# A change to a kernel

A Trainium2 kernel in Tile for eight cores. Each change is traced through the code before it is run; then its result is given, and at the end why.

## The inputs

From the reference program:

~~~python
kernel_name = 'mk_adaln_d1_jaxref_r8_7ec6e3'
~~~

The reference program's inputs, by name, type and shape, before any split over the cores:

~~~text
L0_attn_hidden_states: bfloat16 [4, 1024, 256]
L0_attn_W_qkv: bfloat16 [256, 8192]
L0_attn_W_z: bfloat16 [256, 4096]
L0_attn_W_b: bfloat16 [256, 32]
L0_attn_W_a: bfloat16 [256, 32]
L0_attn_conv_w: bfloat16 [8192, 4]
L0_attn_conv_b: bfloat16 [8192]
L0_attn_dt_bias: bfloat16 [32]
L0_attn_A_log: bfloat16 [32]
L0_attn_norm_gamma: bfloat16 [128]
L0_attn_W_out: bfloat16 [4096, 256]
L0_ffn_w_gate_up: bfloat16 [2048, 256]
L0_ffn_w_down: bfloat16 [256, 1024]
L0_c: bfloat16 [4, 256]
L0_wmod: bfloat16 [256, 1536]
~~~

## The kernel

This version passes the check below.

~~~python
import concourse.bass as bass
from concourse import mybir
from concourse.libnrt import PhysicalAddress
from concourse.kernels.custom_comms.operand import DstId, remote_transfer
from concourse.kernels.custom_comms.subchip_allgather import NODE, plan
BF = mybir.dt.bfloat16
F32 = mybir.dt.float32
A = mybir.AluOpType
F = mybir.ActivationFunctionType
BIG = 30000.0
NH = 16
NC = 8
def input_shard_spec():
    b = ("core_a", "core_b")
    return {
        "L0_attn_hidden_states": (b, None, None),
        "L0_c": (b, None),
        "L0_attn_W_z": (None, "hbm"),
        "L0_attn_W_b": (None, "hbm"),
        "L0_attn_W_a": (None, "hbm"),
        "L0_attn_W_out": ("hbm", None),
        "L0_attn_dt_bias": ("hbm",),
        "L0_attn_A_log": ("hbm",),
    }
def kernel(tc, ins, outs):
    nc = tc.nc
    V, S, G, T, D = nc.vector, nc.scalar, nc.gpsimd, nc.tensor, nc.sync
    half = nc.sync.partition_id() % 2
    x_d, c_d = ins["L0_attn_hidden_states"], ins["L0_c"]
    wqkv, cw, cb = ins["L0_attn_W_qkv"], ins["L0_attn_conv_w"], ins["L0_attn_conv_b"]
    part_d = nc.dram_tensor("part_d", [1024, 256], BF)
    import contextlib
    with contextlib.ExitStack() as es:
        pool = lambda name, bufs=1, **k: es.enter_context(tc.tile_pool(name=name, bufs=bufs, **k))
        cp = pool("const")
        dr = pool("dr", 1, space=bass.MemoryType.DRAM)
        drp = pool("drp", 2, space=bass.MemoryType.DRAM)
        ps = pool("ps", 2, space=bass.MemoryType.PSUM)
        PSN = {"x": 3, "b": 2, "y": 2}
        def psum(tag, dt=F32, cols=512):
            return ps.tile([128, cols], dt, name=tag, tag=tag, bufs=PSN[tag])
        nwp = pool("nw")
        I32 = mybir.dt.int32
        def rsqrt(out, x, n, tag="f"):
            t = nwp.tile([128, 32], I32, name="nw_t" + tag, bufs=1)
            u = nwp.tile([128, 32], F32, name="nw_u" + tag, bufs=1)
            V.tensor_scalar(t[:, 0:n], x.bitcast(I32), 1, None, A.logical_shift_right)
            V.tensor_scalar(t[:, 0:n], t[:, 0:n], -1.0, 1597463007.0, A.mult, A.add)
            y = t[:, 0:n].bitcast(F32)
            for it in range(3):
                V.tensor_tensor(u[:, 0:n], y, y, A.mult)
                V.scalar_tensor_tensor(u[:, 0:n], u[:, 0:n], -0.5, x, A.mult, A.mult)
                V.scalar_tensor_tensor(out if it == 2 else y, u[:, 0:n], 1.5, y, A.add, A.mult)
        def weave(*items):
            live = [[g, float(n), 0, bg] for g, n, bg in [(i + (False,))[:3] for i in items]]
            while any(not l[3] for l in live):
                l = min(live, key=lambda l: (l[2] + 1) / l[1])
                try:
                    next(l[0])
                    l[2] += 1
                except StopIteration:
                    live.remove(l)
        def chain(*gens):
            for g in gens:
                yield from g
        ident = cp.tile([128, 128], BF, name="ident")
        ident_f = cp.tile([128, 128], F32, name="ident_f")
        ones_b = cp.tile([128, 128], BF, name="ones_b")
        mask_big = cp.tile([128, 128], BF, name="mask_big")
        cbv = cp.tile([128, 128], BF, name="cbv")
        onehot = lambda c: ident[:, c:c + 1].to_broadcast([128, 128])
        TT = [cp.tile([128, NH, 128], BF, name=f"TT{i}") for i in range(2)]
        WS = [cp.tile([128, NH, 128], BF, name="W0")] * 2
        mask16 = cp.tile([128, 4, 16], BF, name="mask16")
        Y0 = [cp.tile([128, 8, 4, 32], BF, name=f"Y0_{i}") for i in range(2)]
        Yd = [cp.tile([128, 576], BF, name=f"Yd_{i}") for i in range(2)]
        Y2d = cp.tile([128, 576], BF, name="Y2d")
        rnP = cp.tile([128, 128], F32, name="rnP")
        rstP = cp.tile([128, 128], F32, name="rstP")
        ssb = ps.tile([128, 512], F32, name="ssb", tag="ss", bufs=1)
        d2s = [dr.tile([2, 64, 32, 32], BF, name=f"d2_{i}") for i in range(2)]
        e_d = [dr.tile([128, NH, 128], BF, name=f"e_d{n}") for n in range(NC)]
        cT = cp.tile([128, 2], BF, name="cT")
        wqk = cp.tile([128, 2, 2048], BF, name="wqk")
        wv = cp.tile([128, 2, 2048], BF, name="wv")
        wz = cp.tile([128, 2, 2048], BF, name="wz")
        wout = cp.tile([128, NH, 256], BF, name="wout")
        cwf = cp.tile([128, 32, 4], F32, name="cwf")
        cbqf = cp.tile([128, 16], F32, name="cbqf")
        hT = cp.tile([128, 2, 1027], BF, name="hT")
        modc = cp.tile([128, 4, 2], F32, name="modc")
        gbB = cp.tile([128, 256], BF, name="gbB")
        gaB = cp.tile([128, 256], F32, name="gaB")
        tails = cp.tile([128, 32, 3], BF, name="tails")
        diag = cp.tile([128, 64, 128], BF, name="diag")
        diagv = cp.tile([128, 64, 128], BF, name="diagv")
        gamC = cp.tile([128, 128], F32, name="gamC")
        dj = cp.tile([128, 128], BF, name="dj")
        neG = cp.tile([128, 128], F32, name="neG")
        rows_d = dr.tile([128, 4, 2, 128], BF, name="rows_d")
        expg_d = dr.tile([128, 128], BF, name="expg_d")
        es2 = es
        stg = es2.enter_context(tc.tile_pool(name="stg", bufs=2))
        QK, VT, AT, PT, RQ, D2, OG, OB = {}, {}, {}, {}, {}, {}, {}, {}
        def proj_raw(w, t, t0, s):
            cp_ = V.tensor_copy if s == 0 and w is wv else S.copy
            dst = stg.tile([128, 2, 259], BF, name="raw", bufs=4)
            pr = psum("y")
            for j in range(2):
                for k in range(2):
                    T.matmul(pr[:, 256 * j:256 * j + 256], lhsT=w[:, k, (t + j) * 128:(t + j) * 128 + 128],
                             rhs=hT[:, k, 3 + s * 256:3 + s * 256 + 256], start=(k == 0), stop=(k == 1))
            tl = tails[:, t0 + t:t0 + t + 2, :]
            cp_(dst[:, :, 0:3], tl)
            cp_(dst[:, :, 3:259], pr[:].rearrange("p (a b) -> p a b", a=2))
            if s < 3:
                cp_(tl, pr[:].rearrange("p (a b) -> p a b", a=2)[:, :, 253:256])
            return dst
        def proj_qk(s, gt=None):
            qk = stg.tile([128, 16, 256], BF, name="qk", bufs=3)
            QK[s] = qk
            raws = {}
            pcs = {}
            pnS = stg.tile([128, 2, 16], F32, name="pnS", bufs=1)
            def raw(t):
                raws[t] = proj_raw(wqk, t, 0, s)
                if s == 0:
                    for i in range(8):
                        V.tensor_scalar(diag[:, 4 * t + i, :], ident[:], cwf[:, t + i // 4, i % 4:i % 4 + 1], None, A.mult)
            def conv(t):
                pc = pcs[t] = psum("b" if s == 0 else "y")
                for j in range(2):
                    for i in range(4):
                        T.matmul(pc[:, 256 * j:256 * j + 256], lhsT=diag[:, 4 * (t + j) + i, :], rhs=raws[t][:, j, 3 - i:259 - i], start=(i == 0), stop=(i == 3))
            def act(t):
                for j in range(2):
                    S.activation(qk[:, t + j, :], pcs[t][:, 256 * j:256 * j + 256], F.Silu, bias=cbqf[:, t + j:t + j + 1])
            def norm(t):
                sq = stg.tile([128, 2, 256], BF, name="sqk", bufs=1)
                V.tensor_tensor(sq[:], qk[:, t:t + 2, :], qk[:, t:t + 2, :], A.mult)
                pn = psum("y")
                for cc in range(2):
                    for j in range(2):
                        c0 = cc * 2 + j
                        T.matmul(pn[:, c0:c0 + 1], lhsT=sq[:, j, cc * 128:cc * 128 + 128], rhs=ones_b[:, 0:1], start=True, stop=True)
                V.tensor_copy(pnS[:, :, t:t + 2], pn[:, 0:4].rearrange("p (a b) -> p a b", a=2))
            if s == 0:
                ops = dict(r=raw, c=conv, a=act, n=norm, g=lambda t: next(gt))
                for o in "r0 r2 r4 g g r6 c0 a0 c2 g r8 a2 c4 n0 r10 a4 c6 n2 g r12 a6 c8 n4 r14 a8 c10 n6 a10 c12 n8 a12 c14 n10 a14 n12 n14 g".split():
                    ops[o[0]](int(o[1:] or 0))
                    yield
            else:
                for t in range(0, 24, 2):
                    if t < 16:
                        raw(t)
                        yield
                    if 6 <= t <= 20:
                        conv(t - 6)
                        act(t - 6)
                        yield
                    if t >= 8:
                        norm(t - 8)
                yield
            rn0 = stg.tile([128, 2, 16], F32, name="rn0", bufs=1)
            rn1 = stg.tile([128, 2, 16], F32, name="rn1", bufs=1)
            rq = stg.tile([128, 2, 2, 8], F32, name="rq", bufs=3)
            RQ[s] = rq
            pn = pnS
            V.tensor_scalar(rn0[:, :, 0:8], pn[:, :, 0:8], 128.0, 128e-6, A.mult, A.add)
            V.tensor_scalar(rn0[:, :, 8:16], pn[:, :, 8:16], 1e-6, None, A.add)
            rsqrt(rn1[:].rearrange("p a b -> p (a b)"), rn0[:].rearrange("p a b -> p (a b)"), 32, "q")
            V.tensor_copy(rq[:, 0, :, :], rn1[:, :, 0:8])
            V.tensor_tensor(rq[:, 1, :, :], rn1[:, :, 0:8], rn1[:, :, 0:8], A.mult)
            V.tensor_copy(rnP[:, 0:16].rearrange("p (a b) -> p a b", a=2), rn1[:, :, 8:16])
            yield
            prt = psum("y")[:, 0:128]
            T.transpose(prt, rnP[:], ident_f[:])
            rT = stg.tile([128, 128], BF, name="rT", bufs=1)
            V.tensor_copy(rT[:], prt)
            yield
            for cc in range(2):
                for t in range(0, 8, 4):
                    pb = psum("y")
                    for j in range(4):
                        T.matmul(pb[:, j * 128:j * 128 + 128], lhsT=onehot(cc * 8 + t + j), rhs=rT[:], start=True, stop=True)
                    kk = qk[:, 8 + t:12 + t, cc * 128:cc * 128 + 128]
                    V.tensor_tensor(kk, kk, pb[:].rearrange("p (a b) -> p a b", a=4), A.mult)
                    yield
        with tc.tile_pool(name="setup", bufs=1) as sp:
            cbq = sp.tile([128, 16], BF, name="cbq")
            ones_f = sp.tile([128, 128], F32, name="ones_f")
            upper_f = sp.tile([128, 128], F32, name="upper_f")
            upper = sp.tile([128, 128], BF, name="upper")
            mask_t = sp.tile([128, 64], F32, name="mask_t")
            mask_u = sp.tile([128, 64], F32, name="mask_u")
            wab = sp.tile([128, 2, 32], BF, name="wab")
            cwq = sp.tile([128, 32, 4], BF, name="cwq")
            gam = sp.tile([128, 1], BF, name="gam")
            gamf = sp.tile([128, 1], F32, name="gamf")
            dtb = sp.tile([128, NH], BF, name="dtb")
            alb = sp.tile([128, NH], BF, name="alb")
            wmod = sp.tile([128, 2, 1536], BF, name="wmod")
            xt = sp.tile([128, 8, 256], BF, name="xt")
            seta = stg.tile([128, 16, 256], BF, name="qk", bufs=3)[:].rearrange("p a (b c) -> p (a b) c", b=2)
            SETS = [(seta[:, 0:16, :], seta[:, 16:32, :]),
                    tuple(stg.tile([128, NH, 128], BF, name="pP", bufs=4)[:] for _ in range(2))]
            zt = stg.tile([128, NH, 128], BF, name="at", bufs=2)
            G.memset(zt[:], 0.0)
            z_d = dr.tile([128, NH, 128], BF, name="z_d")
            D.dma_start(out=cT[:], in_=c_d[0:1, :].rearrange("o (k p) -> p (o k)", p=128))
            S.dma_start(out=xt[:], in_=x_d[0, :, :].rearrange("(t p) d -> p t d", p=128))
            D.dma_start(out=wmod[:], in_=ins["L0_wmod"][:, :].rearrange("(k p) n -> p k n", p=128))
            for j in range(2):
                D.dma_start(out=wqk[:, :, 1024 * j:1024 * j + 1024],
                            in_=wqkv[:, bass.ds(half * 1024 + 2048 * j, 1024)].rearrange("(k p) n -> p k n", p=128))
                D.dma_start(out=cwq[:, 8 * j:8 * j + 8, :],
                            in_=cw[bass.ds(half * 1024 + 2048 * j, 1024), :].rearrange("(t p) k -> p t k", p=128))
                D.dma_start(out=cbq[:, 8 * j:8 * j + 8],
                            in_=cb[bass.ds(half * 1024 + 2048 * j, 1024)].rearrange("(t p) -> p t", p=128))
            S.dma_start(out=wab[:, :, 0:16], in_=ins["L0_attn_W_a"][:, :].rearrange("(k p) n -> p k n", p=128))
            S.dma_start(out=wab[:, :, 16:32], in_=ins["L0_attn_W_b"][:, :].rearrange("(k p) n -> p k n", p=128))
            S.dma_start(out=dtb[:], in_=ins["L0_attn_dt_bias"][:].unsqueeze(0).to_broadcast([128, NH]))
            S.dma_start(out=alb[:], in_=ins["L0_attn_A_log"][:].unsqueeze(0).to_broadcast([128, NH]))
            S.dma_start(out=gam[:], in_=ins["L0_attn_norm_gamma"][:].unsqueeze(1))
            D.dma_start(out=cwq[:, 16:32, :], in_=cw[bass.ds(half * 2048 + 4096, 2048), :].rearrange("(t p) k -> p t k", p=128))
            D.dma_start(out=wv[:], in_=wqkv[:, bass.ds(half * 2048 + 4096, 2048)].rearrange("(k p) n -> p k n", p=128))
            D.dma_start(out=wout[:], in_=ins["L0_attn_W_out"][:, :].rearrange("(h p) n -> p h n", p=128))
            D.dma_start(out=z_d[:, :, :], in_=zt[:])
            D.dma_start(out=wz[:], in_=ins["L0_attn_W_z"][:, :].rearrange("(k p) n -> p k n", p=128))
            G.memset(ones_f[:], 1.0)
            G.affine_select(out=ident_f[:], in_=ones_f[:], pattern=[[-1, 128]], compare_op=A.is_equal, fill=0.0, base=0, channel_multiplier=1)
            G.affine_select(out=upper_f[:], in_=ones_f[:], pattern=[[1, 128]], compare_op=A.is_ge, fill=0.0, base=0, channel_multiplier=-1)
            G.affine_select(out=mask_t[:], in_=ones_f[:, 0:64], pattern=[[-32, 4], [0, 16]], compare_op=A.is_ge, fill=0.0, base=-16, channel_multiplier=1)
            G.affine_select(out=mask_u[:], in_=mask_t[:], pattern=[[32, 4], [0, 16]], compare_op=A.is_ge, fill=0.0, base=31, channel_multiplier=-1)
            G.tensor_copy(mask16[:].rearrange("p a b -> p (a b)"), mask_u[:])
            for t in (tails, rnP, rstP, *Y0, *Yd, Y2d):
                G.memset(t[:], 0.0)
            V.tensor_copy(ident[:], ident_f[:])
            V.tensor_copy(upper[:], upper_f[:])
            V.memset(ones_b[:], 1.0)
            V.memset(hT[:, :, 0:3], 0.0)
            V.memset(cbv[:], 0.0)
            D.dma_start(out=cbv[0:16, :], in_=cb[bass.ds(half * 2048 + 4096, 2048)].rearrange("(h c) -> h c", c=128))
            V.tensor_scalar(mask_big[:], upper[:], BIG, -BIG, A.mult, A.add)
            sc = sp.tile([128, 2], BF, name="sc")
            S.activation(sc[:], cT[:], F.Silu)
            eA = sp.tile([128, NH], F32, name="eA")
            S.activation(eA[:], alb[:], F.Exp)
            scb = sp.tile([128, 2, 128], BF, name="scb")
            V.tensor_copy(scb[:], sc[:].unsqueeze(2).to_broadcast([128, 2, 128]))
            st = sp.tile([128, 8, 6], F32, name="st")
            mv = sp.tile([128, 8, 2], F32, name="mv")
            rs = sp.tile([128, 8], F32, name="rs")
            rs0 = sp.tile([128, 8], F32, name="rs0")
            for t in range(8):
                V.bn_stats(st[:, t, :], xt[:, t, :])
                V.bn_aggr(mv[:, t, :], st[:, t, :])
            V.tensor_scalar(rs0[:], mv[:, :, 1], 1e-5, None, A.add)
            rsqrt(rs[:], rs0[:], 8)
            pm = psum("x")
            for m, blk in enumerate((0, 1, 3, 4)):
                for k2 in range(2):
                    col = m * 2 + k2
                    for k in range(2):
                        T.matmul(pm[:, col:col + 1], lhsT=wmod[:, k, blk * 256 + k2 * 128: blk * 256 + k2 * 128 + 128], rhs=sc[:, k:k + 1],
                                 start=(k == 0), stop=(k == 1))
            V.tensor_copy(modc[:].rearrange("p a b -> p (a b)"), pm[:, 0:8])
            V.tensor_scalar(modc[:, 1, :], modc[:, 1, :], 1.0, None, A.add)
            V.tensor_scalar(modc[:, 3, :], modc[:, 3, :], 1.0, None, A.add)
            xn = sp.tile([128, 8, 256], BF, name="xn")
            for g in range(2):
                for t in range(4 * g, 4 * g + 4):
                    V.tensor_scalar(xn[:, t, :], xt[:, t, :], mv[:, t, 0:1], rs[:, t:t + 1], A.subtract, A.mult)
                for k in range(2):
                    pt = psum("x", BF, 1024)
                    for t in range(4):
                        T.transpose(pt[:, t * 128:t * 128 + 128], xn[:, 4 * g + t, k * 128:k * 128 + 128], ident[:])
                    S.activation(hT[:, k, 3 + g * 512:3 + g * 512 + 512], pt[:, 0:512], F.Identity,
                                 scale=modc[:, 1, k:k + 1], bias=modc[:, 0, k:k + 1])
            V.tensor_copy(cbqf[:], cbq[:])
            V.tensor_copy(cwf[:, 0:16, :], cwq[:, 0:16, :])
            G.tensor_copy(cwf[:, 16:32, :], cwq[:, 16:32, :])
            def gates():
                pab = psum("x")
                for t in range(8):
                    for k in range(2):
                        T.matmul(pab[:, t * 32:t * 32 + 32], lhsT=hT[:, k, 3 + t * 128:3 + t * 128 + 128], rhs=wab[:, k, :],
                                 start=(k == 0), stop=(k == 1))
                ab = sp.tile([128, 8, 32], F32, name="ab")
                V.tensor_tensor(ab[:, :, 0:16], pab[:, 0:256].rearrange("p (c n) -> p c n", c=8)[:, :, 0:16],
                                dtb[:].unsqueeze(1).to_broadcast([128, 8, 16]), A.add)
                V.tensor_scalar(ab[:, :, 16:32], pab[:, 0:256].rearrange("p (c n) -> p c n", c=8)[:, :, 16:32], -1.0, None, A.mult)
                yield
                ax = sp.tile([128, 8, 32], F32, name="ax")
                V.scalar_tensor_tensor(ax[:].rearrange("p a b -> p (a b)"), ab[:].rearrange("p a b -> p (a b)"), -1.0, ab[:].rearrange("p a b -> p (a b)"), A.mult, A.min)
                S.activation(ax[:], ax[:], F.Exp)
                S.activation(ax[:], ax[:], F.Ln, bias=1.0)
                V.scalar_tensor_tensor(ab[:].rearrange("p a b -> p (a b)"), ab[:].rearrange("p a b -> p (a b)"), 0.0,
                                       ax[:].rearrange("p a b -> p (a b)"), A.max, A.add)
                gg = sp.tile([128, 8, NH], F32, name="gg")
                V.tensor_tensor(gg[:], ab[:, :, 0:16], eA[:].unsqueeze(1).to_broadcast([128, 8, NH]), A.mult)
                V.tensor_scalar(gg[:], gg[:], -1.0, -28.0, A.mult, A.max)
                yield
                gg2 = gg[:].rearrange("p a b -> p (a b)")
                pG = psum("x")
                T.matmul(pG[:, 0:128], lhsT=upper_f[:], rhs=gg2, start=True, stop=True)
                T.matmul(pG[:, 128:256], lhsT=ones_f[:], rhs=gg2, start=True, stop=True)
                Gt = sp.tile([128, 128], F32, name="Gt")
                Ct = sp.tile([128, 128], F32, name="Ct")
                lb = sp.tile([128, 8, NH], F32, name="lb")
                V.tensor_scalar(lb[:], ab[:, :, 16:32], -1.0, None, A.mult)
                V.tensor_copy(Gt[:], pG[:, 0:128])
                V.tensor_tensor(Ct[:], lb[:].rearrange("p a b -> p (a b)"), Gt[:], A.subtract)
                djf = sp.tile([128, 2, 128], F32, name="djf")
                V.tensor_copy(djf[:, 0, :], pG[:, 128:256])
                V.tensor_tensor(djf[:, 1, :], djf[:, 0, :], Ct[:], A.add)
                pT = psum("x")
                T.transpose(pT[:, 0:128], Gt[:], ident_f[:])
                T.transpose(pT[:, 128:256], Ct[:], ident_f[:])
                gT = sp.tile([128, 128], F32, name="gT")
                V.tensor_copy(gT[:], pT[:, 0:128])
                rows = sp.tile([128, 4, 2, 128], BF, name="rows")
                V.memset(rows[:].rearrange("p a b c -> p (a b c)"), 1.0)
                for q in range(2):
                    V.tensor_copy(rows[:, 2 * q, 1 - q, :], pT[:, q * 128:q * 128 + 128])
                    V.tensor_tensor(rows[:, 2 * q + 1, 1 - q, :], pT[:, q * 128:q * 128 + 128], rows[:, 2 * q, 1 - q, :], A.subtract)
                D.dma_start(out=rows_d[:, :, :, :], in_=rows[:])
                yield
                pg = psum("x")
                for m, blk in enumerate((2, 5)):
                    for k in range(2):
                        T.matmul(pg[:, m * 256:m * 256 + 256], lhsT=scb[:, k, :], rhs=wmod[:, k, blk * 256:blk * 256 + 256],
                                 start=(k == 0), stop=(k == 1))
                g0 = sp.tile([128, 512], F32, name="g0")
                g1 = sp.tile([128, 512], F32, name="g1")
                V.tensor_copy(g0[:], pg[:])
                V.tensor_scalar(g1[:], g0[:], 0.0, 2.0, A.is_ge, A.mult)
                V.scalar_tensor_tensor(g0[:], g0[:], -1.0, g0[:], A.mult, A.max)
                V.tensor_scalar(g0[:], g0[:], 0.25, None, A.max)
                V.scalar_tensor_tensor(g1[:], g1[:], -1.0, g0[:], A.add, A.mult)
                V.tensor_copy(gbB[:], g1[:, 256:512])
                V.tensor_copy(gamf[:], gam[:])
                V.tensor_copy(gaB[:], g1[:, 0:256])
                V.tensor_scalar(gamf[:], gamf[:], 0.5, None, A.mult)
                V.tensor_scalar(wout[:], wout[:], gamf[:], None, A.mult)
                for t in range(16):
                    G.tensor_tensor(diagv[:, 4 * t:4 * t + 4, :], ident[:].unsqueeze(1).to_broadcast([128, 4, 128]),
                                    cwf[:, 16 + t, :].unsqueeze(2).to_broadcast([128, 4, 128]), A.mult)
                yield
                S.activation(gamC[:], djf[:, 0, :], F.Exp)
                S.activation(dj[:], djf[:, 1, :], F.Exp)
                S.activation(neG[:], Gt[:], F.Exp)
                V.tensor_scalar(neG[:], neG[:], -1.0, None, A.mult)
                expg = sp.tile([128, 128], BF, name="expg")
                S.activation(expg[:], gT[:], F.Exp)
                D.dma_start(out=expg_d[:, :], in_=expg[:])
                yield
            with tc.manual_schedule(engines={mybir.EngineType.Activation, mybir.EngineType.PE}):
                weave((proj_qk(0, gates()), 60))
        w1 = es2.enter_context(tc.tile_pool(name="w1", bufs=2))
        So = w1.tile([128, NH, 128], BF, name="Sst", bufs=1)
        EE = {}
        def load_rows(ns):
            for n in ns:
                b = 32 * (n % 4)
                for w in range(2):
                    (D if n < 2 else G).dma_start(out=SETS[n // 4][w][b:b + 4, :, :], in_=rows_d[n * NH:n * NH + NH, :, w, :].rearrange("h r t -> r h t"))
        def decay(ns):
            for n in ns:
                el, er = SETS[n // 4]
                b = slice(32 * (n % 4), 32 * (n % 4) + 4)
                if n < 2:
                    et = EE[n] = w1.tile([128, NH, 128], BF, name="ee", bufs=2)
                else:
                    et = stg.tile([128, NH, 128], BF, name="vt", bufs=4)
                for g in range(4):
                    pe = psum("x")
                    p4 = pe[:].rearrange("p (a b) -> p a b", a=4)
                    mb = mask_big[:].unsqueeze(1).to_broadcast([128, 4, 128])
                    on_pe = n >= 2 and g % 2 == 0
                    if on_pe:
                        T.matmul(p4, lhsT=ident[:], rhs=mb, start=True, stop=False)
                    for j in range(4):
                        T.matmul(pe[:, j * 128:j * 128 + 128], lhsT=el[b, 4 * g + j, :], rhs=er[b, 4 * g + j, :], start=not on_pe, stop=(j == 3 or not on_pe))
                    if not on_pe:
                        V.tensor_tensor(p4, p4, mb, A.add)
                    S.activation(et[:, 4 * g:4 * g + 4, :].rearrange("p a b -> p (a b)"), pe[:], F.Exp)
                    yield
                if n >= 2:
                    G.dma_start(out=e_d[n][:, :, :], in_=et[:])
        def proj_v(s):
            rv = {}
            def conv(q, cc):
                if s not in VT:
                    VT[s] = [stg.tile([128, NH, 128], BF, name="vt", bufs=4) for _ in range(2)]
                vt = VT[s]
                pv = psum("y")
                for j in range(4):
                    r = rv[2 * q + j // 2]
                    T.matmul(pv[:, j * 128:j * 128 + 128], lhsT=onehot(4 * q + j), rhs=cbv[:], start=True, stop=False)
                    for i in range(4):
                        c0 = 3 + cc * 128 - i
                        T.matmul(pv[:, j * 128:j * 128 + 128], lhsT=r[:, j % 2, c0:c0 + 128], rhs=diagv[:, 16 * q + 4 * j + i, :],
                                 start=False, stop=(i == 3))
                S.activation(vt[cc][:, 4 * q:4 * q + 4, :].rearrange("p a b -> p (a b)"), pv[:], F.Silu)
            for q in range(5):
                for u in range(2):
                    if q < 4:
                        rv[2 * q + u] = proj_raw(wv, 4 * q + 2 * u, 16, s)
                        yield
                    if q > 0:
                        conv(q - 1, u)
                        yield
        def prep(n):
            s, cc = n // 2, n % 2
            if n >= 2:
                EE[n] = w1.tile([128, NH, 128], BF, name="ee", bufs=2)
                D.dma_start(out=EE[n][:], in_=e_d[n][:, :, :])
            tk = slice(cc * 128, cc * 128 + 128)
            qk = QK[s]
            at = stg.tile([128, NH, 128], BF, name="at", bufs=2)
            pP = stg.tile([128, NH, 128], BF, name="pP", bufs=4)
            AT[n], PT[n] = at, pP
            ee = EE[n]
            for g in range(4):
                pk = psum("b")
                for w in range(2):
                    for j in range(2):
                        kh = 2 * g + j
                        T.matmul(pk[:, (2 * w + j) * 128:(2 * w + j) * 128 + 128], lhsT=qk[:, 8 + kh, tk], rhs=qk[:, 8 * (1 - w) + kh, tk], start=True, stop=True)
                kks = w1.tile([128, 2, 2, 128], BF, name="kks", bufs=2)
                S.copy(kks[:].rearrange("p a b c -> p (a b c)"), pk[:])
                e4 = ee[:, 4 * g:4 * g + 4, :].rearrange("p (a b) c -> p a b c", b=2)
                for w, dst in ((0, at), (1, pP)):
                    V.tensor_tensor(dst[:, 4 * g:4 * g + 4, :].rearrange("p (a b) c -> p a b c", b=2),
                                    kks[:, w, :, :].unsqueeze(2).to_broadcast([128, 2, 2, 128]), e4, A.mult)
                yield
        def inv(n):
            E = V if n == 0 else G
            d1 = drp.tile([64, 32, 32], BF, name="d1")
            for r in range(4):
                D.dma_start(out=d1[16 * r:16 * r + 16, :, :].rearrange("h j i -> j h i"), in_=AT[n][32 * r:32 * r + 32, :, 32 * r:32 * r + 32])
            a16 = w1.tile([128, 16, 16], BF, name="a16", bufs=2)
            t16 = w1.tile([128, 16, 16], F32, name="t16", bufs=2)
            tmp = w1.tile([128, 16, 16], BF, name="tmp16", bufs=2)
            o16 = w1.tile([128, 2, 16, 16], BF, name="o16", bufs=2)
            for u in range(2):
                us = slice(16 * u, 16 * u + 16)
                D.dma_start(out=a16[64 * u:64 * u + 64, :, :], in_=d1[:, us, us])
            E.memset(t16[:], 0.0)
            E.memset(t16[:].rearrange("p a b -> p (a b)")[:, ::17], 1.0)
            yield
            for j in range(15):
                m = 15 - j
                E.tensor_tensor(tmp[:, :m, :j + 1], a16[:, j, j + 1:].unsqueeze(2).to_broadcast([128, m, j + 1]),
                                t16[:, j:j + 1, :j + 1].to_broadcast([128, m, j + 1]), A.mult)
                E.tensor_tensor(t16[:, j + 1:, :j + 1], t16[:, j + 1:, :j + 1], tmp[:, :m, :j + 1], A.subtract)
                yield
            for w in range(2):
                E.tensor_copy(o16[:, w, :, :], t16[:] if w == 0 else t16[:].rearrange("p a b -> p b a"))
                for u in range(2):
                    us = slice(16 * u, 16 * u + 16)
                    D.dma_start(out=d2s[n % 2][w, :, us, us], in_=o16[64 * u:64 * u + 64, w, :, :])
            yield
        def merge(n):
            tt, at, W, d2 = TT[n % 2], AT[n], WS[n % 2], d2s[n % 2]
            b = [slice(32 * r, 32 * r + 32) for r in range(4)]
            G.memset(W[b[1], :, 0:32], 0.0)
            for w, dst in ((0, W), (1, tt)):
                for r in range(4):
                    D.dma_start(out=dst[b[r], :, b[r]], in_=d2[w, 16 * r:16 * r + 16, :, :].rearrange("h i c -> i h c"))
            yield
            MM = lambda out, lhsT, rhs: T.matmul(out, lhsT=lhsT, rhs=rhs, start=True, stop=True)
            for step in range(6):
                for g8 in range(2):
                    half_step(step, g8, tt, at, W, MM)
                    yield
        def half_step(step, g8, tt, at, W, MM):
            b = [slice(32 * r, 32 * r + 32) for r in range(4)]
            hs = slice(g8 * 8, g8 * 8 + 8)
            hd = range(8 * g8, 8 * g8 + 8)
            y0, yd, y2 = Y0[g8], Yd[g8], Y2d
            m4 = lambda v: v.rearrange("p (m c) -> p m c", m=4)
            m2 = lambda v: v.rearrange("p (a c) -> p a c", a=2)
            ydv = yd[:, 0:512].rearrange("p (h c) -> p h c", h=8)
            y2v = y2[:, 0:512].rearrange("p (h c) -> p h c", h=8)
            if step == 0:
                p0 = psum("b")
                for i, h in enumerate(hd):
                    MM(m4(p0[:, i * 64:i * 64 + 64]), at[:, h, :], m4(W[:, h, :])[:, :, 0:16])
                V.tensor_tensor(y0[:, :, :, 0:16], p0[:].rearrange("p (h m c) -> p h m c", h=8, m=4),
                                mask16[:].unsqueeze(1).to_broadcast([128, 8, 4, 16]), A.mult)
            elif step == 1:
                pb = psum("b")
                for i, h in enumerate(hd):
                    MM(m4(pb[:, i * 64:i * 64 + 64]), tt[:, h, :], y0[:, i, :, 0:16])
                pa = psum("b")
                for i, h in enumerate(hd):
                    MM(m4(pa[:, i * 64:i * 64 + 64]), y0[:, i, :, :].rearrange("p m c -> p (m c)"), m4(tt[:, h, :])[:, :, 16:32])
                va = pa[:].rearrange("p (h m c) -> p h m c", h=8, m=4)
                vb = pb[:].rearrange("p (h m c) -> p h m c", h=8, m=4)
                for r in range(3):
                    wsl = W[b[r], hs, 32 * r:32 * r + 16]
                    V.tensor_tensor(wsl, wsl, vb[b[r], :, r, :], A.subtract)
                for r in range(4):
                    S.mul(tt[32 * r:32 * r + 16, hs, 32 * r + 16:32 * r + 32], va[32 * r:32 * r + 16, :, r, :], -1.0)
            elif step == 2:
                p1 = psum("b")
                v1 = p1[:].rearrange("p (h c) -> p h c", h=8)
                for i, h in enumerate(hd):
                    MM(m2(v1[:, i, :]), at[:, h, :], m2(W[:, h, :])[:, :, 0:32])
                V.tensor_copy(ydv[b[1], :, 0:32], v1[b[1], :, 0:32])
                V.tensor_copy(ydv[b[3], :, 32:64], v1[b[3], :, 32:64])
            elif step == 3:
                p3 = psum("b")
                v3 = p3[:, 0:256].rearrange("p (h c) -> p h c", h=8)
                for i, h in enumerate(hd):
                    MM(v3[:, i, :], tt[:, h, :], ydv[:, i, 0:32])
                p2 = psum("b")
                v2 = p2[:].rearrange("p (h c) -> p h c", h=8)
                for i, h in enumerate(hd):
                    MM(m2(v2[:, i, :]), yd[:, 64 * i:64 * i + 128], m2(tt[:, h, :])[:, :, 32:64])
                S.mul(W[b[1], hs, 0:32], v3[b[1], :, :], -1.0)
                S.mul(tt[b[0], hs, 32:64], v2[b[0], :, 0:32], -1.0)
                S.mul(tt[b[2], hs, 96:128], v2[b[1], :, 32:64], -1.0)
            elif step == 4:
                p4 = psum("b")
                v4 = p4[:].rearrange("p (h c) -> p h c", h=8)
                for i, h in enumerate(hd):
                    MM(v4[:, i, :], at[:, h, :], W[:, h, 0:64])
                S.copy(y2v[64:128, :, :], v4[64:128, :, :])
            else:
                p5 = psum("b")
                v5 = p5[:].rearrange("p (h c) -> p h c", h=8)
                for i, h in enumerate(hd):
                    MM(v5[:, i, :], y2[:, 64 * i:64 * i + 128], tt[:, h, 64:128])
                S.mul(tt[0:64, hs, 64:128], v5[0:64, :, :], -1.0)
        def seq(n):
            s, cc = n // 2, n % 2
            tk = slice(cc * 128, cc * 128 + 128)
            tt, qk, vt, pP = TT[cc], QK[s], VT[s][cc], PT[n]
            ogs = OG[n] = {}
            ktok = w1.tile([128, 8, 128], BF, name="ktok", bufs=1)
            if n < NC - 1:
                pt = psum("x", BF, 1024)
                for kh in range(8):
                    T.transpose(pt[:, kh * 128:kh * 128 + 128], qk[:, 8 + kh, tk], ident[:])
                S.copy(ktok[:].rearrange("p a b -> p (a b)"), pt[:])
            bbs, qgs, kds, rrs, uus, tzs = {}, {}, {}, {}, {}, {}
            def st0(q):
                kv = slice(2 * q, 2 * q + 2)
                if n < NC - 1:
                    kd = w1.tile([128, 4, 128], BF, name="kd", bufs=2)
                    kds[q] = kd
                    for h2 in range(2):
                        c0 = n * NH + 4 * q + h2
                        G.tensor_tensor(kd[:, h2:4:2, :], ktok[:, kv, :], dj[:, c0:c0 + 3:2].unsqueeze(2).to_broadcast([128, 2, 128]), A.mult)
                if n == 0:
                    return
                if q % 2 == 0:
                    bbs[q // 2] = w1.tile([128, 8, 128], BF, name="bb", bufs=2)
                    D.dma_start(out=bbs[q // 2][:], in_=expg_d[n * NH + 4 * q:n * NH + 4 * q + 8, :].unsqueeze(0).to_broadcast([128, 8, 128]))
                b4 = bbs[q // 2][:, 4 * (q % 2):4 * (q % 2) + 4, :].rearrange("p (a b) c -> p a b c", b=2)
                qg = qgs[q] = w1.tile([128, 4, 128], BF, name="qg", bufs=2)
                V.tensor_tensor(qg[:].rearrange("p (a b) c -> p a b c", b=2),
                                qk[:, 2 * q:2 * q + 2, tk].unsqueeze(2).to_broadcast([128, 2, 2, 128]), b4, A.mult)
            def st1(q):
                if n == 0:
                    return
                p1 = psum("x")
                for j in range(4):
                    T.matmul(p1[:, j * 128:j * 128 + 128], lhsT=qk[:, 8 + 2 * q + j // 2, tk], rhs=So[:, 4 * q + j, :], start=True, stop=True)
                rr = rrs[q] = w1.tile([128, 4, 128], BF, name="rr", bufs=2)
                for j in range(4):
                    h = 4 * q + j
                    V.scalar_tensor_tensor(rr[:, j, :], p1[:, j * 128:j * 128 + 128], neG[:, n * NH + h:n * NH + h + 1], vt[:, h, :], A.mult, A.add)
            def stz(q):
                pz = psum("x")
                for j in range(4):
                    h = 4 * q + j
                    for k in range(2):
                        T.matmul(pz[:, j * 128:j * 128 + 128], lhsT=wz[:, k, h * 128:h * 128 + 128],
                                 rhs=hT[:, k, 3 + n * 128:3 + n * 128 + 128], start=(k == 0), stop=(k == 1))
                tz = tzs[q] = w1.tile([128, 4, 128], BF, name="tz", bufs=1)
                S.activation(tz[:].rearrange("p a b -> p (a b)"), pz[:], F.Tanh, scale=0.5)
            def st2(q):
                p2 = psum("x")
                for j in range(4):
                    T.matmul(p2[:, j * 128:j * 128 + 128], lhsT=tt[:, 4 * q + j, :],
                             rhs=rrs[q][:, j, :] if n > 0 else vt[:, 4 * q + j, :], start=True, stop=True)
                uu = uus[q] = w1.tile([128, 4, 128], BF, name="uu", bufs=2)
                S.copy(uu[:].rearrange("p a b -> p (a b)"), p2[:])
            def st3(q):
                hs = slice(4 * q, 4 * q + 4)
                uu = uus[q]
                p4 = psum("x")
                for j in range(4):
                    h = 4 * q + j
                    if n > 0:
                        T.matmul(p4[:, j * 128:j * 128 + 128], lhsT=So[:, h, :], rhs=qgs[q][:, j, :], start=True, stop=False)
                    T.matmul(p4[:, j * 128:j * 128 + 128], lhsT=uu[:, j, :], rhs=pP[:, h, :], start=(n == 0), stop=True)
                sq = w1.tile([128, 4, 128], BF, name="osq", bufs=1)
                S.activation(sq[:].rearrange("p a b -> p (a b)"), p4[:], F.Square)
                og = ogs[q] = w1.tile([128, 4, 128], BF, name="og", bufs=6)
                V.scalar_tensor_tensor(og[:].rearrange("p a b -> p (a b)"), tzs[q][:].rearrange("p a b -> p (a b)"), 1.0, p4[:], A.add, A.mult)
                if n < NC - 1:
                    p3 = psum("x")
                    for j in range(4):
                        T.matmul(p3[:, j * 128:j * 128 + 128], lhsT=kds[q][:, j, :], rhs=uu[:, j, :], start=True, stop=True)
                    if n > 0:
                        for j in range(4):
                            h = 4 * q + j
                            V.scalar_tensor_tensor(So[:, h, :], So[:, h, :], gamC[:, n * NH + h:n * NH + h + 1], p3[:, j * 128:j * 128 + 128], A.mult, A.add)
                    else:
                        V.tensor_copy(So[:, hs, :].rearrange("p a b -> p (a b)"), p3[:])
                return sq
            def st4(q, sq):
                for j in range(4):
                    c0 = (n % 2) * 16 + 4 * q + j
                    T.matmul(ssb[:, c0:c0 + 1], lhsT=sq[:, j, :], rhs=ones_b[:, 0:1], start=True, stop=True)
            st0(0)
            yield
            prev = None
            for q in range(4):
                if q < 3:
                    st0(q + 1)
                st1(q)
                yield
                stz(q)
                if prev is not None:
                    st4(q - 1, prev)
                yield
                st2(q)
                yield
                prev = st3(q)
                yield
            st4(3, prev)
            yield
        def fin(n):
            rq, og = RQ[n // 2], OG[n]
            cc = n % 2
            rst0 = w1.tile([128, 8, 2], F32, name="rst0", bufs=1)
            c0 = cc * 16
            V.tensor_tensor(rst0[:], ssb[:, c0:c0 + 16].rearrange("p (a b) -> p a b", b=2), rq[:, 1, cc, :].unsqueeze(2).to_broadcast([128, 8, 2]), A.mult)
            r2 = rst0[:].rearrange("p a b -> p (a b)")
            V.tensor_scalar(r2, r2, 1.0 / 128, 1e-6, A.mult, A.add)
            rst1 = w1.tile([128, 8, 2], F32, name="rst1", bufs=1)
            rsqrt(rst1[:].rearrange("p a b -> p (a b)"), r2, 16)
            V.tensor_tensor(rstP[:, 0:16].rearrange("p (a b) -> p a b", b=2), rst1[:], rq[:, 0, cc, :].unsqueeze(2).to_broadcast([128, 8, 2]), A.mult)
            yield
            prt = ssb[:, 128:256]
            T.transpose(prt, rstP[:], ident_f[:])
            rT = w1.tile([128, 128], BF, name="rT", bufs=1)
            V.tensor_copy(rT[:], prt)
            yield
            for q in range(4):
                pb = psum("b" if n >= 6 else "x")
                for j in range(4):
                    T.matmul(pb[:, j * 128:j * 128 + 128], lhsT=onehot(4 * q + j), rhs=rT[:], start=True, stop=True)
                V.tensor_tensor(og[q][:].rearrange("p a b -> p (a b)"), og[q][:].rearrange("p a b -> p (a b)"), pb[:], A.mult)
                yield
            po = ssb[:, 256:512]
            for h in range(NH):
                T.matmul(po, lhsT=og[h // 4][:, h % 4, :], rhs=wout[:, h, :], start=(h == 0), stop=(h == NH - 1))
            ob = w1.tile([128, 256], BF, name="ob", bufs=1)
            V.tensor_tensor(ob[:], po, gaB[:], A.mult)
            OB[n] = ob
            D.dma_start(out=part_d[n * 128:n * 128 + 128, :], in_=ob[:])
            yield
        view = lambda t, a, b: t[:, a:b, :].rearrange("p a b -> p (a b)")
        wnat = view(diag, 0, 32).rearrange("p (t d) -> p t d", t=16)
        wdn = view(diag, 32, 48).rearrange("p (k n) -> p k n", k=2)
        wdT = view(diag, 48, 64).rearrange("p (i d) -> p i d", i=8)
        x1 = view(diagv, 0, 16).bitcast(F32).rearrange("p (i d) -> p i d", i=4)
        h2T = view(diagv, 16, 24).rearrange("p (k n) -> p k n", k=2)
        xn2 = view(diagv, 24, 32).rearrange("p (i d) -> p i d", i=4)
        xh = view(diagv, 32, 40).rearrange("p (i d) -> p i d", i=4)
        own = view(diagv, 40, 48).rearrange("p (i d) -> p i d", i=4)
        sgs = view(diagv, 48, 54).rearrange("p (i d) -> p i d", i=2)
        hh = wv[:].rearrange("p a b -> p (a b)")
        wguT = wqk
        def ffn_weights():
            D.dma_start(out=wnat, in_=ins["L0_ffn_w_gate_up"][:, :].rearrange("(t p) d -> p t d", p=128))
            D.dma_start(out=wdn, in_=ins["L0_ffn_w_down"][:, :].rearrange("(k p) n -> p k n", p=128))
            yield
            for i in range(0, 16, 4):
                pt = psum("y", BF, 1024)
                for k in range(2):
                    for j in range(4):
                        T.transpose(pt[:, (4 * k + j) * 128:(4 * k + j) * 128 + 128], wnat[:, i + j, k * 128:k * 128 + 128], ident[:])
                S.copy(wguT[:, :, i * 128:i * 128 + 512], pt[:].rearrange("p (k n) -> p k n", k=2))
                yield
            for i in range(0, 8, 4):
                pt = psum("y", BF, 1024)
                for j in range(4):
                    for k in range(2):
                        T.transpose(pt[:, (2 * j + k) * 128:(2 * j + k) * 128 + 128], wdn[:, k, (i + j) * 128:(i + j) * 128 + 128], ident[:])
                V.tensor_tensor(wdT[:, i:i + 4, :], pt[:].rearrange("p (i d) -> p i d", i=4), gbB[:].unsqueeze(1).to_broadcast([128, 4, 256]), A.mult)
                yield
        chip = [list(range(8))]
        same = plan(2, 0) == plan(2, 1)
        def exchange(dst, pairs):
            with tc.collective(replica_groups=chip, shared_outs=[dst], sems=2) as cc:
                passed = cc.remote_sem_update_broadcast(cc.sems[1]).ins
                for arm in tc.SwitchCoreId([mybir.EngineType.Pool], n=NODE if same else 4 * NODE):
                    me = plan(2, arm.node_id_4 & 1)[arm.pa.phys]
                    to = me.writes[1 - me.rank]
                    pa = PhysicalAddress.from_phys(to.dst)
                    for d, src in pairs:
                        cc.remote_dma_fused([remote_transfer(dst_ids=[DstId(rid=pa.rid, pnc=pa.pnc)], dma_engine_mask=to.engines,
                                                             remote_sem=cc.sems[0].sem, src=src(me.rank), dst=d)])
                cc.wait_inc(cc.sems[0], 8 * len(pairs), acquire=[dst])
                cc.wait_inc(cc.sems[1], passed.remote_sem_inc(), acquire=[dst])
        def ffn(i0, ni, recv):
            N = 128 * ni
            if ni == 3:
                for i in range(3):
                    D.dma_start(out=own[:, i, :], in_=part_d[bass.ds(half * 128 + i * 256, 128), :])
            else:
                for c in range(2):
                    D.dma_start(out=own[64 * c:64 * c + 64, 3, :], in_=part_d[bass.ds(half * 64 + 768 + 128 * c, 64), :])
            st = w1.tile([128, 3, 6], F32, name="st2", bufs=1)
            mv = w1.tile([128, 3, 2], F32, name="mv2", bufs=1)
            rs = w1.tile([128, 3], F32, name="rs2", bufs=1)
            rs0 = w1.tile([128, 3], F32, name="rs02", bufs=1)
            for i in range(ni):
                V.tensor_tensor(x1[:, i0 + i, :], xh[:, i0 + i, :], own[:, i0 + i, :], A.add)
            for i in range(ni):
                V.tensor_tensor(x1[:, i0 + i, :], x1[:, i0 + i, :], recv[:, i, :], A.add)
                V.bn_stats(st[:, i, :], x1[:, i0 + i, :])
                V.bn_aggr(mv[:, i, :], st[:, i, :])
            yield
            V.tensor_scalar(rs0[:, 0:ni], mv[:, 0:ni, 1], 1e-5, None, A.add)
            rsqrt(rs[:, 0:ni], rs0[:, 0:ni], ni, "g")
            for i in range(ni):
                V.tensor_scalar(xn2[:, i0 + i, :], x1[:, i0 + i, :], mv[:, i, 0:1], rs[:, i:i + 1], A.subtract, A.mult)
            yield
            for k in range(2):
                pt = psum("y", BF, 1024)
                for i in range(ni):
                    T.transpose(pt[:, i * 128:i * 128 + 128], xn2[:, i0 + i, k * 128:k * 128 + 128], ident[:])
                V.tensor_scalar(h2T[:, k, i0 * 128:i0 * 128 + N], pt[:, 0:N], modc[:, 3, k:k + 1], modc[:, 2, k:k + 1], A.mult, A.add)
            yield
            hv = hh[:, i0 * 1024:i0 * 1024 + 8 * N].rearrange("p (i n) -> p i n", i=8)
            step = 2 if ni == 1 else 1
            for i in range(0, 8, step):
                pgu = [psum("y"), psum("y")]
                for u in range(2):
                    for j in range(step):
                        c0 = u * 1024 + (i + j) * 128
                        for k in range(2):
                            T.matmul(pgu[u][:, j * N:j * N + N], lhsT=wguT[:, k, c0:c0 + 128], rhs=h2T[:, k, i0 * 128:i0 * 128 + N], start=(k == 0), stop=(k == 1))
                sg = sgs[:, (i // step) % 2, 0:step * N]
                S.activation(sg, pgu[0][:, 0:step * N], F.Silu)
                V.tensor_tensor(hv[:, i:i + step, :].rearrange("p a b -> p (a b)"), sg, pgu[1][:, 0:step * N], A.mult)
                yield
            for i in range(ni):
                pf = psum("y")
                for j in range(8):
                    T.matmul(pf[:, 0:256], lhsT=hv[:, j, i * 128:i * 128 + 128], rhs=wdT[:, j, :], start=(j == 0), stop=(j == 7))
                V.tensor_tensor(xn2[:, i0 + i, :], x1[:, i0 + i, :], pf[:, 0:256], A.add)
                yield
        def gather(dst, src, i0, ni):
            with tc.collective(replica_groups=chip, shared_outs=[dst], sems=1) as cc:
                inc = cc.remote_dma_broadcast_einops(dst, src, remote_sem=cc.sems[0], repeat="R p f -> S p R f")
                cc.wait_inc(cc.sems[0], inc, acquire=[dst])
            for r in range(8):
                q = D if r % 2 else S
                if ni == 3:
                    o = outs[0][r // 2, :, :].rearrange("(i h p) d -> h p i d", h=2, p=128)[r % 2, :, 0:3, :]
                    q.dma_start(out=o, in_=dst[:, r, :].rearrange("p (i d) -> p i d", i=3))
            if ni == 1:
                for h in range(2):
                    for c in range(2):
                        t0 = 768 + 128 * c + 64 * h
                        (D if c else S).dma_start(out=outs[0][:, t0:t0 + 64, :].rearrange("b p d -> p b d"), in_=dst[64 * c:64 * c + 64, h:8:2, :])
        R1 = view(diagv, 54, 60).rearrange("p (i d) -> p i d", i=3)
        R2 = view(diagv, 60, 62).rearrange("p (i d) -> p i d", i=1)
        def hp(g, off=1200):
            while True:
                with tc.high_priority(offset=off):
                    try:
                        next(g)
                    except StopIteration:
                        return
                yield
        EN = mybir.EngineType
        with tc.manual_schedule(engines={EN.Activation, EN.PE}):
            load_rows(range(2))
            for t in (*TT, WS[0]):
                D.dma_start(out=t[:], in_=z_d[:, :, :])
            for t in d2s:
                D.dma_start(out=t[:, :, :, :].rearrange("w (a b) c d -> (w a) (b c d)", a=64), in_=zt[:].rearrange("p a b -> p (a b)")[:, 0:1024])
            load_rows(range(2, 8))
            q1, v0 = proj_qk(1), proj_v(0)
            for _ in range(3):
                next(q1)
            weave((hp(decay((0, 1))), 8))
            weave((hp(prep(0)), 4))
            i0 = hp(inv(0))
            next(i0)
            weave((hp(prep(1)), 4))
            i1 = hp(inv(1))
            next(i1)
            for k in range(14):
                next(q1)
                next(i0)
            for _ in i0:
                pass
            m0 = hp(merge(0))
            next(m0)
            dk = decay(range(2, 8))
            for k in range(24):
                next(dk)
                if k < 16:
                    next(i1)
                if k in (1, 3, 5):
                    next(v0)
                if k >= 6:
                    next(q1, None)
            for _ in dk:
                pass
            weave((i1, 1), (v0, 17))
        weave((m0, 13))
        def overlap(q, v):
            for _ in range(15):
                next(q)
                yield
            for _ in range(8):
                next(v)
                yield
                next(q)
                yield
            yield from v
        def take(g, k):
            for _ in range(k):
                next(g, None)
                yield
        C = chain(overlap(proj_qk(2), proj_v(1)), overlap(proj_qk(3), proj_v(2)), proj_v(3), ffn_weights())
        Cn = [27, 12, 27, 12, 16, 9]
        pv = part_d[:, :].rearrange("(i h p) d -> h p i d", h=2, p=128)
        for n in range(NC):
            sq = hp(seq(n), 2500)
            items = [(sq, 18)]
            if n < NC - 1:
                items.append((hp(merge(n + 1)), 13))
            if n < NC - 2:
                pi = chain(prep(n + 2), inv(n + 2))
                items[1:1] = [(hp(pi), 60), (hp(take(C, Cn[n])), 30)]
            if n == 6:
                for i in range(3):
                    D.dma_start(out=xh[:, i, :], in_=x_d[0, bass.ds(half * 128 + i * 256, 128), :])
                for c in range(2):
                    D.dma_start(out=xh[64 * c:64 * c + 64, 3, :], in_=x_d[0, bass.ds(half * 64 + 768 + 128 * c, 64), :])
                weave((fin(5), 10), *[i + (True,) for i in items])
                exchange(R1, [(R1, lambda rank: pv[1 - rank, :, 0:3, :])])
                f1 = ffn(0, 3, R1)
                weave(*items, (f1, 12, True))
            elif n == 7:
                weave(*items, (hp(fin(6)), 10), (f1, 14, True))
            else:
                weave(*items, *([(hp(fin(n - 1)), 10)] if n else []))
        g1 = view(diag, 0, 48).rearrange("p (r f) -> p r f", r=8)
        weave((hp(fin(7), 2500), 7), (f1, 5, True))
        hf = lambda rank: slice(64 - 64 * rank, 128 - 64 * rank)
        exchange(R2, [(R2[0:64, 0, :], lambda rank: part_d[832 - 64 * rank:896 - 64 * rank, :]),
                      (R2[64:128, 0, :], lambda rank: part_d[960 - 64 * rank:1024 - 64 * rank, :])])
        weave((f1, 1))
        gather(g1, view(diagv, 24, 30), 0, 3)
        weave((ffn(3, 1, R2), 1))
        g2 = wz[:, 0, :].rearrange("p (r f) -> p r f", r=8)
        gather(g2, view(diagv, 30, 32), 3, 1)
~~~

## The check

Each version is built for the chip and then run in the instruction-level simulator with its race detector on. The run must end, and the outputs must be finite and agree with the reference within bounds. A version can fail by a data race, a semaphore race, a deadlock, NaN or inf, wrong values, a read of memory that it has not written, or a refusal by the build. The simulator fills memory that was never written with NaN and refuses most reads of bytes that still belong to an earlier tile. Tile gives a tile its slot at its first write; tiles of one tag take their slots in the order in which the code first writes them, while other ready work may be reordered; a deadlock over slots is found when the kernel is built.

## Change 1, to the kernel above

~~~diff
--- before.py
+++ after.py
@@ -836,8 +836,8 @@
             for _ in range(k):
                 next(g, None)
                 yield
-        C = chain(overlap(proj_qk(2), proj_v(1)), overlap(proj_qk(3), proj_v(2)), proj_v(3), ffn_weights())
-        Cn = [27, 12, 27, 12, 16, 9]
+        C = chain(overlap(proj_qk(2), proj_v(1)), proj_v(2), overlap(proj_qk(3), proj_v(3)), ffn_weights())
+        Cn = [27, 12, 20, 27, 8, 9]
         pv = part_d[:, :].rearrange("(i h p) d -> h p i d", h=2, p=128)
         for n in range(NC):
             sq = hp(seq(n), 2500)
~~~

### Trace

1. The diff has two lines.
 - `C = chain(...)`: `proj_v(2)` now runs alone before `proj_qk(3)`, which is paired with `proj_v(3)`. Touched: tags "raw" (4), "vt" (4), "qk" (3), "rq" (3), PSUM "y" (2), `tails`, and the dicts `QK`, `VT`, `RQ`.
 - `Cn`: 27,12,27,12,16,9 becomes 27,12,20,27,8,9, the steps taken by `take(C, Cn[n])` in trip n.

2. Step counts. `proj_qk(s>0)`: 8 yields for raw (t=0..14), 8 for conv/act (t=6..20), one after the loop, one after `rq`, one after `rT`, four in the last loops: 23. `proj_v`: 8 raw and 8 conv: 16. `overlap`: 15 + 16 + the 8 that v has left = 39. `ffn_weights`: 1+4+2 = 7. The old sums are 39, 39, 16, 9; the new ones are 39, 16+39 = 55 = 20+27+8, then 9. The nine cover seven yields and the end, and `next(g, None)` absorbs the surplus.

3. Is `QK[3]` complete before `prep(6)`, which n=4 weaves? After n=2, 4 steps of the second overlap are done; after n=3, 31. Positions 1-15 advance q; positions 16-31 alternate v and q, so position 31 is q's 23rd step, behind the last `V.tensor_tensor(kk, kk, pb...)`. It is traced at the end of n=3. There is no slack, but no missing step: `QK[3]` is whole, and normalised, before `qk = QK[s]` in `prep(6)`.

4. Are `VT` values in time? `seq(2)` takes `VT[1]`, finished by n=1. `seq(4)` takes `VT[2]`: 16 steps finish inside n=2. `seq(6)` takes `VT[3]`: positions 32-39 are the eight remaining v steps, run in n=4. `fin(6)` takes `RQ[3]`, set in n=3. No KeyError, and no read precedes its writer.

5. `tails`: `proj_raw` copies `tl` and rewrites it `if s < 3`. Order for the v columns 16-31 is still s=1,2,3, and for q columns 0-15 s=2,3. The columns are disjoint. Closed.

6. Tag "raw": alone, `proj_qk` has raw(0),(2),(4),(6) live before conv(0): four. At position 15, conv(12) is done, so only raw(14) remains when v starts; conv(14) at position 17 frees it, before v's third tile. `proj_v` itself has rv 0..3 before conv(0,1): four. `proj_v(2)` writes its last conv before q3's first raw. No wait is circular.

7. Tags "qk" and "rq": `seta`, QK0, QK1 fill three; QK2 takes the first and QK3 takes QK0's, last read by `seq(1)`. RQ3 needs RQ0, last read by `fin(1)`, traced in n=2. RQ3 is now written in n=3, later than before, so both are easier.

8. Tag "vt": VT2 takes the VT0 slots in n=2, after `seq(1)`. VT3 needs the VT1 slots. VT3[0] is first written at v's step 4, position 22; VT1[0] was last read by `seq(2)`. VT3[1] comes with conv(0,1), v's step 6, position 26, which is item 22 of n=3: weave key 22/30 = 0.733. `seq(3)` reads VT1[1] in `st1(3)`, its step 14: 14/18 = 0.778. So the first write of the new tile is traced before the last read of the old. Can this overwrite live data, or deadlock?

9. The tile's release depends on all its accessors, so the activation into VT3[1] waits for the `rr` of `st1(3)`; no overwrite. For a cycle, `st1(3)` would have to need something behind that activation. While it waits, its `pv` keeps one PSUM "y" slot, and later "y" users of n=3, all of C, may queue. `st1(3)` uses "x", `rr`, `So`, `neG`, QK[1]; earlier stages use "x", `qg`, `bb`, `kd`, `uu`, `tz`, `og`. `fin(2)` uses `ssb` and "x"; `merge(4)` and `prep(5)` use "b", with AT[5] on AT[3]'s slot, released by `merge(3)` in n=2. None takes "y", "raw" or "vt", or reads VT3, QK3 or RQ3.

10. Could engine queue order close the cycle instead? This loop stands after the `with tc.manual_schedule(...)` block, so PE and Activation may be reordered. `seq` runs under `hp(seq(n), 2500)` against 1200 for C; ready work of `seq(3)` goes ahead of an activation without a slot. The wait ends.

11. Aliased storage: `ffn_weights` rewrites `diag` and `wqk` in n=5, after q3 in n=3; the `diagv` and `wv` views are first written from n=6, after `proj_v(3)` in n=4. The exchanges and their semaphores are untouched, and operands and sizes are the same.

12. No fault was found. The riskiest access is the first write of VT3[1] in n=3, ahead of `st1(3)` in the trace; it is closed by the release after all readers and by `p1 = psum("x")`, which keeps `seq(3)` off "y". The second is QK3, ending exactly at step 31. The forecast is a pass, with a small remainder for a slot deadlock.

Verdict before the run: it passes the check (chance of passing: 87 in 100).

### Result

The version passed the check.

## Why change 1 passed

A near version produced NaN or inf:

~~~text
concourse.bass_interp.WorkerFailure: Worker process crashed during simulation: 4 (exit code 1), 6 (exit code 1)
Worker 4 raised bass_rust.NonfiniteError: dt.float32@x_7007_set:[[512, 128], [1, 512]]_acted has 136 nonfinite elements, 0.20751953125%
(The other workers' errors are in this exception's `raised`, and on stderr.)
~~~

From that version to this one:

~~~diff
--- before.py
+++ after.py
@@ -838,5 +838,5 @@
                 yield
         C = chain(overlap(proj_qk(2), proj_v(1)), proj_v(2), overlap(proj_qk(3), proj_v(3)), ffn_weights())
-        Cn = [27, 12, 16, 23, 16, 9]
+        Cn = [27, 12, 20, 27, 8, 9]
         pv = part_d[:, :].rearrange("(i h p) d -> h p i d", h=2, p=128)
         for n in range(NC):
~~~

The place most easily broken is the in-place key normalisation of `proj_qk(3)`, `V.tensor_tensor(kk, kk, pb...)`, against `prep(6)`, which reads `qk[:, 8 + kh, tk]` in trip n=4. Tile orders conflicting accesses to a tile as the Python writes them. A read written before the multiply therefore gets the raw keys, and no race is reported.

`Cn = [27, 12, 20, 27, 8, 9]` keeps it right. Trip n=2 spends 16 steps on `proj_v(2)` and 4 on the overlap, and n=3 spends 27. Position 31 is the 23rd and last step of `proj_qk(3)`.

The near version's 16 and 23 stop at position 23, step 19 of `proj_qk(3)`, just after `rT`. All four multiplies fall into n=4. There `(hp(pi), 60)` wins its ties with the take at 30, so all four steps of `prep(6)` come before position 25, the first multiply.

Raw keys then enter `at` and `pP`, and the triangular inverse likely grows out of range. The message shows 136 nonfinite values of 65536 under the name of an fp32 `x` tile with `_acted`. That is likely the PSUM tag "x" read by an activation in `seq(6)`; the message does not name the line.

On a chip. No chip run of this version is shown, and a pass in the simulator leaves that open.

The trace in hindsight. The forecast was right. Step 3 decided it: 4 + 27 = 31, the 23rd step of `proj_qk(3)`. Its "There is no slack" is too strict: `prep(6)` has `cc` = 0 and reads only the first 128 columns, whose two multiplies lie at positions 25 and 27. The other two, at 29 and 31, are first needed by `prep(7)` in n=5, so at least four positions were to spare. The near version shows only that position 23 is too early. 

The counts hold on recounting: 23, 16, 39 and 7 steps; 0.733 against 0.778 in step 8; four "raw" tiles in step 6. Step 12 ranked VT3[1] above QK3, while the only fault shown by a run lay at QK3. Step 10 rested partly on how Tile treats ready work of higher priority. The pass settles the slot doubt of steps 8 to 10 for the build and the simulator.

To carry over. When generators are reordered and advanced by hand-set step counts, count to the exact step at which an in-place update is written, and check that it precedes the first consumer in the trace; Tile orders a too-early read faithfully and reports no race.
